# A change to a kernel

A Trainium2 kernel in Tile for eight cores. Each change is traced through the code before it is run; then its result is given, and at the end why.

## The inputs

From the reference program:

~~~python
kernel_name = 'mk_decoder_preln_d1_seqx_r4_e17f54'
~~~

The reference program's inputs, by name, type and shape, before any split over the cores:

~~~text
x: bfloat16 [4, 512, 512]
ctx_2048: bfloat16 [4, 512, 512]
L0_attn_wq: bfloat16 [512, 2048]
L0_attn_wk: bfloat16 [512, 512]
L0_attn_wv: bfloat16 [512, 512]
L0_attn_wo: bfloat16 [2048, 512]
L0_ffn_Wg: bfloat16 [512, 8]
L0_ffn_W1: bfloat16 [8, 512, 704]
L0_ffn_W3: bfloat16 [8, 512, 704]
L0_ffn_W2: bfloat16 [8, 704, 512]
L0_ffn_sw1: bfloat16 [512, 704]
L0_ffn_sw3: bfloat16 [512, 704]
L0_ffn_sw2: bfloat16 [704, 512]
~~~

## The kernel

This version passes the check below. Parts that the changes do not touch are left out, as marked.

~~~python
import numpy as np
import ml_dtypes
import concourse.bass as bass
from concourse import mybir
from concourse.masks import make_identity
from concourse.replica_groups import get_cc_xor_peer_info
from concourse.libnrt import logical_to_physical_core_id, get_dma_mask_from_physical, CoreAddress
F32 = mybir.dt.float32
BF = mybir.dt.bfloat16
I32 = mybir.dt.int32
U32 = mybir.dt.uint32
AF = mybir.ActivationFunctionType
ALU = mybir.AluOpType
AX = mybir.AxisListType
POOL = mybir.EngineType.Pool
SPLIT = 2.0 ** 20
SUBN = 1.5 * 2.0 ** 14
GRP = [list(range(8))]
PAIR = [[0, 1], [2, 3], [4, 5], [6, 7]]
MT = [128, 128, 128, 128, 96, 96]
MO = [0, 128, 256, 384, 512, 608]
def input_shard_spec():
    b = ("core_a", "core_b")
    a = ("core_a", "core_b", "hbm")
    return {
        "x": (b, None, None),
        "ctx_2048": (b, None, None),
# ... lines 28 to 30 left out
        "L0_attn_wo": ("hbm", None),
        "L0_ffn_W1": (a, None, None),
        "L0_ffn_W3": (a, None, None),
        "L0_ffn_W2": (a, None, None),
    }
def _rope_table():
    pos = np.arange(512, dtype=np.float32)
    fr = (10000.0 ** (-np.arange(0, 64, 2, dtype=np.float32) / 64)).astype(np.float32)
    th = np.outer(fr, pos).astype(np.float32)
    cs = np.stack([np.cos(th), np.sin(th)], 1)
    return np.tile(cs, (4, 1, 1)).astype(ml_dtypes.bfloat16)
class _InOrder:
    def __init__(self, tc, eng):
        self.tc, self.eng, self.on = tc, eng, False
    def __getattr__(self, name):
        fn = getattr(self.eng, name)
        def call(*a, **k):
            ins = fn(*a, **k)
            return self.tc.keep_in_program_order(ins) if self.on else ins
        return call
def kernel(tc, ins, outs):
    nc = tc.nc
    G, SP = nc.gpsimd, nc.sync
    T, S, V = _InOrder(tc, nc.tensor), _InOrder(tc, nc.scalar), _InOrder(tc, nc.vector)
    pid = nc.partition_id(engines=[mybir.EngineType.DVE])
    par = pid % 2
    with (
        tc.sbuf_pool(name="cst", bufs=1) as cst,
        tc.sbuf_pool(name="big", bufs=1) as big,
        tc.sbuf_pool(name="wrk", bufs=2) as wrk,
        tc.sbuf_pool(name="sml", bufs=4) as sml,
        tc.psum_pool(name="psA", bufs=2) as psA,
        tc.psum_pool(name="psB", bufs=2) as psB,
        tc.psum_pool(name="psC", bufs=2) as psC,
        tc.tile_pool(name="drm", bufs=1, space=bass.MemoryType.DRAM) as drm,
    ):
        xt = big.tile([128, 4, 512], BF, name="xt")
        xsrc = ins["x"][0].rearrange("(n p) d -> p n d", p=128)
        for t in range(4):
            SP.dma_start(out=xt[:, t], in_=xsrc[:, t])
        wk = big.tile([128, 4, 256], BF, name="wk")
        SP.dma_start(out=wk[:], in_=ins["L0_attn_wk"].rearrange("(n p) d -> p n d", p=128))
        cs = cst.tile([128, 2, 512], BF, name="cs")
        SP.dma_start(out=cs[:], in_=nc.inline_tensor(_rope_table(), name="ropetab")[:])
        wq = big.tile([128, 4, 1024], BF, name="wq", tag="wqsel")
        wqs = ins["L0_attn_wq"].rearrange("(n p) d -> p n d", p=128)
        for t in range(4):
            SP.dma_start(out=wq[:, t], in_=wqs[:, t])
        wv = big.tile([128, 4, 256], BF, name="wv")
        SP.dma_start(out=wv[:], in_=ins["L0_attn_wv"].rearrange("(n p) d -> p n d", p=128))
        cx = big.tile([128, 4, 512], BF, name="cx")
        SP.dma_start(out=cx[:], in_=ins["ctx_2048"][0].rearrange("(n p) d -> p n d", p=128))
        wo = big.tile([128, 8, 512], BF, name="wo")
        SP.dma_start(out=wo[:], in_=ins["L0_attn_wo"].rearrange("(n p) d -> p n d", p=128))
        wg = cst.tile([128, 4, 16], BF, name="wg")
        SP.dma_start(out=wg[:, :, 0:8], in_=ins["L0_ffn_Wg"].rearrange("(n p) d -> p n d", p=128))
        def load_ffn(nm, a1, a3, a2):
            w1 = big.tile([128, 4, 704], BF, name=nm + "1")
            SP.dma_start(out=w1[:], in_=a1.rearrange("(n p) d -> p n d", p=128))
            w3 = big.tile([128, 4, 704], BF, name=nm + "3")
            SP.dma_start(out=w3[:], in_=a3.rearrange("(n p) d -> p n d", p=128))
            w2 = big.tile([128, 6, 512], BF, name=nm + "2")
            SP.dma_start(out=w2[:, 0:4], in_=a2[0:512].rearrange("(n p) d -> p n d", p=128))
            SP.dma_start(out=w2[0:96, 4:6], in_=a2[512:704].rearrange("(n p) d -> p n d", p=96))
            return w1, w3, w2
        sw = load_ffn("sw", ins["L0_ffn_sw1"], ins["L0_ffn_sw3"], ins["L0_ffn_sw2"])
        ew = load_ffn("ew", ins["L0_ffn_W1"][0], ins["L0_ffn_W3"][0], ins["L0_ffn_W2"][0])
        ones = cst.tile([128, 512], BF, name="ones")
        V.memset(ones[:], 1.0)
        wrm = psC.tile([128, 512], F32, name="mm")
        for _ in range(17):
            T.matmul(wrm[:], lhsT=ones[:, 0:128], rhs=ones[:], start=True, stop=True)
        ident = cst.tile([128, 128], BF, name="ident")
        make_identity(nc, ident[:])
        vx = big.tile([128, 4, 4, 65], BF, name="vx")
        def rsqrt(y, var, n, eps=1e-5):
            vh = sml.tile([128, n], F32, name="vh%d" % n)
            V.tensor_scalar(vh[:], var, eps, 0.5, ALU.add, ALU.mult)
            V.tensor_scalar(y.bitcast(I32), vh[:].bitcast(I32), -0.5, float(0x5F3759DF - (1 << 22)), ALU.mult, ALU.add)
            for _ in range(2):
                t = sml.tile([128, n], F32, name="nt%d" % n)
                if n == 1:
                    V.scalar_tensor_tensor(t[:], y, vh[:], y, ALU.mult, ALU.mult)
# ... lines 114 to 116 left out
                V.scalar_tensor_tensor(y, t[:], 1.5, y, ALU.subtract, ALU.mult)
            return vh
        def ln_stats(src):
            st = sml.tile([128, 6], F32, name="st")
            V.bn_stats(st[:], src)
            mv = sml.tile([128, 2], F32, name="mv")
            V.bn_aggr(mv[:], st[:])
            return mv
        def transpose4(src, dst, both=True, pool=0):
            ps_, nm_ = ((psC, "mm"), (psB, "pv"), (psA, "big"))[pool]
            tp = ps_.tile([128, 4, 128], BF, name=nm_)
            for k in range(4):
                T.transpose(tp[:, k], src[:, k * 128:(k + 1) * 128], ident[:])
            if both == "act":
                S.copy(dst, tp[:])
            elif both:
                S.copy(dst[:, 0:2], tp[:, 0:2])
                V.tensor_copy(dst[:, 2:4], tp[:, 2:4])
            else:
                V.tensor_copy(dst, tp[:])
        def e4m3_round(q, d, a, b):
            V.scalar_tensor_tensor(d[:, a:b], q[:, a:b], SPLIT, q[:, a:b], ALU.mult, ALU.subtract)
            V.scalar_tensor_tensor(q[:, a:b], q[:, a:b], SPLIT, d[:, a:b], ALU.mult, ALU.subtract)
            V.tensor_scalar(q[:, a:b], q[:, a:b], SUBN, SUBN, ALU.add, ALU.subtract)
        xnT = big.tile([128, 4, 512], BF, name="xnT", tag="xnh")
        mv4 = cst.tile([128, 4, 2], F32, name="mv4")
        for t in range(4):
            st = sml.tile([128, 6], F32, name="st")
            V.bn_stats(st[:], xt[:, t])
            V.bn_aggr(mv4[:, t], st[:])
        eps = cst.tile([128, 1], F32, name="eps")
        G.memset(eps[:], 1e-5)
        rs4 = cst.tile([128, 4], F32, name="rs4")
        S.activation(rs4[:], mv4[:, :, 1], AF.Sqrt, bias=eps[:])
        V.reciprocal(rs4[:], rs4[:])
        for t in range(4):
            xn = wrk.tile([128, 512], BF, name="xn", bufs=4)
            V.tensor_scalar(xn[:], xt[:, t], mv4[:, t, 0:1], rs4[:, t:t + 1], ALU.subtract, ALU.mult)
            tp = (psC, psB)[t // 2].tile([128, 4, 128], BF, name=("mm", "pv")[t // 2])
# ... lines 156 to 158 left out
        def proj_rope(lhs, outA, outB):
            ps = psA.tile([128, 2, 512], F32, name="big")
            for hf in range(2):
                for k in range(4):
                    T.matmul(ps[:, hf], lhsT=lhs(k, hf), rhs=xnT[:, k], start=(k == 0), stop=(k == 3))
            ab = wrk.tile([128, 2, 512], BF, name="ab")
            S.copy(ab[:], ps[:])
            c = wrk.tile([128, 2, 512], BF, name="rc")
            s = wrk.tile([128, 2, 512], BF, name="rsn")
            V.tensor_mul(c[:], ab[:], cs[:, 0:1].to_broadcast([128, 2, 512]))
            V.tensor_mul(s[:], ab[:], cs[:, 1:2].to_broadcast([128, 2, 512]))
            V.tensor_sub(outA, c[:, 0], s[:, 1])
            V.tensor_add(outB, c[:, 1], s[:, 0])
        kAB = big.tile([128, 2, 512], BF, name="kAB", tag="kx")
        wkp = big.tile([128, 4, 2, 128], BF, name="wkp")
        wk5 = wk[:].rearrange("p k (g h d) -> p k g h d", g=4, h=2)
        for h in range(2):
            G.tensor_copy(wkp[:, :, h].rearrange("p k (g d) -> p k g d", g=4), wk5[:, :, :, h])
        identf = cst.tile([128, 128], F32, name="identf")
        iot8 = cst.tile([128, 8], F32, name="iot8")
        G.iota(iot8[:], pattern=[[1, 8]], base=0, channel_multiplier=0, allow_small_or_imprecise_dtypes=True)
        own1 = cst.tile([128, 1], F32, name="own1")
        V.tensor_copy(own1[:], iot8[:, bass.ds(par, 1)])
        own0 = cst.tile([128, 1], F32, name="own0")
        V.tensor_scalar(own0[:], own1[:], -1.0, 1.0, ALU.mult, ALU.add)
        V.tensor_copy(identf[:], ident[:])
        V.memset(wg[:, :, 8:9], 1.0 / 512.0)
        ca = cst.tile([128, 16], F32, name="ca")
        V.tensor_reduce(ca[:], cx[:].rearrange("p n (b k) -> p (n b) k", b=4), axis=AX.X, op=ALU.max,
                        apply_absolute_value=True)
        proj_rope(lambda k, hf: wkp[:, k, hf], kAB[:, 0], kAB[:, 1])
        qAB = big.tile([128, 2, 4, 512], BF, name="qAB", tag="qx")
        wqp = big.tile([128, 4, 8, 128], BF, name="wqp", tag="wqx")
        for k in range(4):
            (V.tensor_copy if k == 3 else G.tensor_copy)(
                wqp[:, k].rearrange("p c (g d) -> p c g d", g=4), wq[:, k].rearrange("p (g c d) -> p c g d", g=4, c=8))
        def q_mm(half, jp, ps, parts):
            for jj, hf in parts:
                for k in range(4):
                    T.matmul(ps[:, jj, hf], lhsT=wqp[:, k, 4 * jp + 2 * jj + hf], rhs=xnT[:, k, 256 * half:256 * half + 256],
                             start=(k == 0), stop=(k == 3))
        def q_rope(half, jp, ps):
            tk = slice(256 * half, 256 * half + 256)
            ab = wrk.tile([128, 2, 2, 256], BF, name="ab")
            S.copy(ab[:], ps[:])
            c = wrk.tile([128, 2, 2, 256], BF, name="rc")
            s = wrk.tile([128, 2, 2, 256], BF, name="rsn")
            for z, dst in ((0, c), (1, s)):
                V.tensor_mul(dst[:].rearrange("p j h t -> p (j h) t"), ab[:].rearrange("p j h t -> p (j h) t"),
                             cs[:, z, tk].unsqueeze(1).to_broadcast([128, 4, 256]))
            V.tensor_sub(qAB[:, 0, 2 * jp:2 * jp + 2, tk], c[:, :, 0], s[:, :, 1])
            V.tensor_add(qAB[:, 1, 2 * jp:2 * jp + 2, tk], c[:, :, 1], s[:, :, 0])
        HALVES = ((0, 0), (0, 1), (1, 0), (1, 1))
        T.on = S.on = V.on = True
        for half, jp in ((0, 0), (0, 1), (1, 0)):
            qp = psA.tile([128, 2, 2, 256], F32, name="big")
            q_mm(half, jp, qp, HALVES)
            q_rope(half, jp, qp)
        G.memset(vx[:, :, :, 64:65], 1.0)
        def v_proj(t):
            if True:
                ps = psC.tile([128, 256], F32, name="mm")
                for k in range(4):
                    T.matmul(ps[:], lhsT=xnT[:, k, t * 128:(t + 1) * 128], rhs=wv[:, k], start=(k == 0), stop=(k == 3))
                S.copy(vx[:, t, :, 0:64], ps[:].rearrange("p (g d) -> p g d", g=4))
        pts, ob, oTs = {}, {}, {}
        QI = {1: 0, 3: 1, 0: 2, 2: 3}
        rcs = cst.tile([128, 4, 16], F32, name="rcs")
        KBS = {qb: [qb] + list(range(qb)) for qb in range(4)}
        def scores(qb, kb, gp, warm=0, wide=True):
            if gp == 0:
                pts[qb, kb] = wrk.tile([128, 4, 4, 128], BF, name="pt", bufs=8)
            sp = psA.tile([128, 2, 512], F32, name="big")
            for _ in range(warm):
                T.matmul(sp[:, 0], lhsT=ones[:, 0:128], rhs=ones[:], start=True, stop=True)
            for gl in range(2 if wide else 0):
                r = slice(64 * gl, 64 * gl + 64)
                T.matmul(sp[:, gl], lhsT=k2[r, gp, kb * 128:(kb + 1) * 128], rhs=q2[r, gp, :, qb * 128:(qb + 1) * 128],
                         start=True, stop=True, tile_position=(64 * gl, 0))
            for hf in range(0 if wide else 2):
                for g in (2 * gp, 2 * gp + 1):
                    r = slice(32 * g, 32 * g + 32)
                    T.matmul(sp[:, g % 2], lhsT=kAB[r, hf, kb * 128:(kb + 1) * 128],
                             rhs=qAB[r, hf, :, qb * 128:(qb + 1) * 128], start=(hf == 0), stop=(hf == 1),
                             tile_position=(32 * g, 0))
            sl = pts[qb, kb][:, 2 * gp:2 * gp + 2]
            S.activation(sl.rearrange("p a j q -> p (a j q)"), sp[:].rearrange("p a q -> p (a q)"), AF.Exp, scale=0.125)
            if kb == qb:
                s8 = sl.rearrange("p a j q -> p (a j) q")
                with tc.high_priority():
                    G.affine_select(out=s8, in_=s8, compare_op=ALU.is_ge, fill=0.0, base=0,
                                    pattern=[[0, 8], [1, 128]], channel_multiplier=-1)
        def attn_pv(qb, *gs):
            if 0 in gs:
                ob[qb] = wrk.tile([128, 16, 64], BF, name="o", bufs=2)
            for g in gs:
                pv = psB.tile([128, 4, 65], F32, name="pv")
                for j in range(4):
                    for kb in KBS[qb]:
                        T.matmul(pv[:, j], lhsT=pts[qb, kb][:, g, j], rhs=vx[:, kb, g], start=(kb == qb), stop=(kb == KBS[qb][-1]))
                rc = rcs[:, QI[qb], 4 * g:4 * g + 4]
                V.reciprocal(rc, pv[:, :, 64])
                V.tensor_tensor(ob[qb][:, 4 * g:4 * g + 4], pv[:, :, 0:64], rc.unsqueeze(2).to_broadcast([128, 4, 64]), ALU.mult)
        def attn_tr(qb, *hs, both=False, pool=0):
            if 0 in hs:
                oTs[qb] = wrk.tile([128, 8, 128], BF, name="oT")
            o2 = ob[qb][:].rearrange("p h d -> p (h d)")
            for h in hs:
                transpose4(o2[:, 512 * h:512 * h + 512], oTs[qb][:, 4 * h:4 * h + 4], both=both, pool=pool)
        wps = {}
        def attn_wo(qb, *cs_, add=True, alloc=True):
            if 0 in cs_ and alloc:
                wps[qb] = psC.tile([128, 512], F32, name="mm")
            for c in cs_:
                T.matmul(wps[qb][:], lhsT=oTs[qb][:, c], rhs=wo[:, c], start=(c == 0), stop=(c == 7))
            if 7 in cs_:
                attn_fin({3: 0, 1: 0, 2: 1, 0: 1}[qb], {3: 0, 2: 0, 1: 1, 0: 1}[qb], wps[qb], add)
        part = [big.tile([128, 2, 512], BF, name=f"part{i}") for i in range(2)]
        acc = [big.tile([128, 512], F32, name=f"acc{i}") for i in range(2)]
        def attn_fin(i, slot, ps, add=True):
            S.copy(part[i][:, slot], ps[:])
            if add:
                attn_acc(i, slot, ps)
        def attn_acc(i, slot, ps):
            own = (own1, own0)[slot]
            if slot == 1:
                xo = xt[:].rearrange("p a d -> p (a d)")[:, bass.ds((par * 2 + (1 - i)) * 512, 512)]
                V.scalar_tensor_tensor(acc[i][:], ps[:], own[:], xo, ALU.mult, ALU.add)
            else:
                V.scalar_tensor_tensor(acc[i][:], ps[:], own[:], acc[i][:], ALU.mult, ALU.add)
        recvs = [big.tile([128, 512], BF, name=f"recv{i}") for i in range(2)]
        def exchange(i):
            recv = recvs[i]
            with tc.collective(replica_groups=GRP, shared_outs=[recv[:]], sems=1, alternate_barrier_sems=True) as cc:
                (r,) = cc.sems
                for arm in tc.SwitchCoreId([POOL], n=512):
                    p = get_cc_xor_peer_info(arm.logical, 1, node_id_4=arm.node_id_4)
                    cc.remote_dma(recv[:], part[i][:, arm.logical % 2], remote_sem=r, pid=p.peer_pid,
                                  routing_id=p.peer_routing_id, dma_engine_mask=p.peer_dma_mask)
                cc.wait_inc(r, 16, acquire=[recv[:]])
        x2 = big.tile([128, 2, 512], F32, name="x2")
        x3 = [big.tile([128, 512], BF, name=f"x3_{i}") for i in range(2)]
        x3T = big.tile([128, 4, 256], BF, name="x3T")
        rs3 = cst.tile([128, 2], F32, name="rs3")
        l8 = cst.tile([128, 2, 8], F32, name="l8")
        m8 = cst.tile([128, 2, 8], F32, name="m8")
        oh = cst.tile([128, 2, 8], BF, name="oh")
        xall = [big.tile([128, 8, 512], BF, name=f"xall{i}", tag=("wqx", "qx")[i]) for i in range(2)]
        ohall = cst.tile([128, 8, 16], BF, name="ohall")
        hS = big.tile([128, 6, 256], BF, name="hS")
        s2 = [dict(), dict()]
        def std_of(var):
            sd = sml.tile([128, 1], F32, name="sd")
            S.activation(sd[:], var, AF.Sqrt, bias=eps[:])
            return sd
        def s2_x1(i):
            x1 = wrk.tile([128, 512], F32, name="x1")
            (G, V)[i].tensor_tensor(x1[:], acc[i][:], recvs[i][:], ALU.add)
            s2[i]["x1"] = x1
        def s2_stats(i):
            s2[i]["mv"] = ln_stats(s2[i]["x1"][:])
        def s2_center(i):
# ... lines 321 to 324 left out
            xc = wrk.tile([128, 512], F32, name="xc", tag="rsn")
            V.tensor_scalar(xc[:], x1[:], mv[:, 0:1], None, ALU.subtract)
            am = sml.tile([128, 4], F32, name="am")
            cl = sml.tile([128, 1], F32, name="cl")
# ... lines 329 to 333 left out
        def s2_scale(i):
            am, cl, mv = s2[i]["am"], s2[i]["cl"], s2[i]["mv"]
            rs = sml.tile([128, 1], F32, name="rs")
            if not i:
                vh = rsqrt(rs[:], mv[:, 1:2], 1)
                V.tensor_scalar(cl[:], vh[:], rs[:], 2e-4, ALU.mult, ALU.mult)
            ainv = sml.tile([128, 4], F32, name="ainv")
            V.tensor_scalar(ainv[:], am[:], cl[:], 1.0 / 448.0, ALU.max, ALU.mult)
            asc = sml.tile([128, 4], F32, name="asc")
            V.reciprocal(asc[:], ainv[:])
            dsc = sml.tile([128, 4], F32, name="dsc")
            if not i:
                V.tensor_scalar(dsc[:], ainv[:], rs[:], None, ALU.mult)
            s2[i].update(ainv=ainv, asc=asc, rs=rs, dsc=dsc, dq=wrk.tile([128, 4, 128], BF, name="adq"))
        def s2_mul(i, *bs):
            xc, asc = s2[i]["xc"], s2[i]["asc"]
            for b in bs:
                xb = xc[:, b * 128:(b + 1) * 128]
                V.tensor_scalar(xb, xb, asc[:, b:b + 1], None, ALU.mult)
        def pin(ins):
            return tc.keep_in_program_order(ins)
        def s2_split(i, a, b):
            xc = s2[i]["xc"]
            c = wrk.tile([128, 512], F32, name="qc", tag="rc")
            d = wrk.tile([128, 512], F32, name="qd", tag="ab")
            V.tensor_scalar(c[:, a:b], xc[:, a:b], SPLIT + 1.0, None, ALU.mult)
            pin(G.tensor_tensor(d[:, a:b], c[:, a:b], xc[:, a:b], ALU.subtract))
            pin(G.tensor_tensor(xc[:, a:b], c[:, a:b], d[:, a:b], ALU.subtract))
        def s2_subn(i, a, b):
            xq = s2[i]["xc"][:, a:b]
            V.tensor_scalar(xq, xq, SUBN, SUBN, ALU.add, ALU.subtract)
        def s2_roundB():
            xc, asc = s2[1]["xc"], s2[1]["asc"]
            d = wrk.tile([128, 256], F32, name="qdl", tag="qdl", bufs=1)
            x4 = xc[:, 256:512].rearrange("p (b k) -> p b k", b=2)
            pin(G.tensor_tensor(x4, x4, asc[:, 2:4].unsqueeze(2).to_broadcast([128, 2, 128]), ALU.mult))
            s2_mul(1, 0, 1)
            s2_subn(0, 0, 512)
# ... lines 372 to 378 left out
            s2_deq(1, 0, 1)
            s2_dT(0, both=False)
            s2_lg(0)
            s2_xattn(0, 0, 1)
            s2_subn(1, 256, 512)
            s2_deq(1, 2, 3)
        def s2_x1b(i):
            x1b = wrk.tile([128, 512], BF, name="x1b")
            S.copy(x1b[:], s2[i]["x1"][:])
            s2[i]["x1b"] = x1b
        def s2_deq(i, *bs):
            dq, xc, dsc = s2[i]["dq"], s2[i]["xc"], s2[i]["dsc"]
            for b in bs:
                xb = xc[:, b * 128:(b + 1) * 128]
                if b < 3 + (1 - i):
                    S.activation(dq[:, b], xb, AF.Copy, scale=dsc[:, b:b + 1])
                else:
                    V.tensor_scalar(dq[:, b], xb, dsc[:, b:b + 1], None, ALU.mult)
        def s2_x1T(i):
            x1T = wrk.tile([128, 4, 128], BF, name="x1T")
            transpose4(s2[i]["x1b"][:], x1T[:], both="act")
            s2[i]["x1T"] = x1T
        def s2_dT(i, both=True):
            dT = wrk.tile([128, 4, 128], BF, name="dT")
            transpose4(s2[i]["dq"][:].rearrange("p b k -> p (b k)"), dT[:], both=both)
            s2[i]["dT"] = dT
        def s2_lg(i):
            x1T, dT = s2[i]["x1T"], s2[i]["dT"]
            lg = psB.tile([128, 16], F32, name="pv")
            for k in range(4):
                T.matmul(lg[:, 0:9], lhsT=x1T[:, k], rhs=wg[:, k, 0:9], start=(k == 0), stop=False)
            for k in range(4):
                T.matmul(lg[:, 0:9], lhsT=dT[:, k], rhs=gw[:, k, 0:9], start=False, stop=(k == 3))
            s2[i]["lg"] = lg
        def s2_xattn(i, *ks):
            if 0 in ks:
                s2[i]["ps"] = psC.tile([128, 512], F32, name="mm")
            ps = s2[i]["ps"]
            for k in ks:
                T.matmul(ps[:], lhsT=s2[i]["dT"][:, k], rhs=wT[:, k], start=(k == 0), stop=(k == 3))
        def s2_gates():
            nm = sml.tile([128, 2], F32, name="nm2")
            i8 = sml.tile([128, 2, 8], U32, name="i8")
            ixf = sml.tile([128, 2], F32, name="ixf")
            L = [(1 - i, s2[i]["lg"]) for i in range(2)]
# ... lines 424 to 434 left out
        def s2_x2(i):
            lt = 1 - i
            V.tensor_tensor(x2[:, lt], s2[i]["x1"][:], s2[i]["ps"][:], ALU.add)
        def s2_x3a(i):
            s2[i]["mv3"] = ln_stats(x2[:, 1 - i])
            s2[i]["sd3"] = std_of(s2[i]["mv3"][:, 1:2])
        def s2_x3b(i):
            lt, mv, sd = 1 - i, s2[i]["mv3"], s2[i]["sd3"]
            V.reciprocal(rs3[:, lt:lt + 1], sd[:])
            V.tensor_scalar(x3[lt][:], x2[:, lt], mv[:, 0:1], rs3[:, lt:lt + 1], ALU.subtract, ALU.mult)
        def warm(n, pool=0):
            wm = psB.tile([128, 1, 512], F32, name="pv") if pool else psA.tile([128, 2, 512], F32, name="big")
            for _ in range(n):
                T.matmul(wm[:, 0], lhsT=ones[:, 0:128], rhs=ones[:], start=True, stop=True)
        def s2_x3T(lt):
            transpose4(x3[lt][:], x3T[:, :, lt * 128:lt * 128 + 128], both="act")
        ustr = cst.tile([128, 128], BF, name="ustr")
# ... lines 452 to 454 left out
        em = cst.tile([128, 8], F32, name="em")
        V.tensor_reduce(em[:], identf[:].rearrange("p (t e) -> p e t", e=8), axis=AX.X, op=ALU.add)
        tpre = cst.tile([128, 16, 8], BF, name="tpre")
        V.tensor_copy(tpre[:], em[:].unsqueeze(1).to_broadcast([128, 16, 8]))
        G.affine_select(out=tpre[:], in_=tpre[:], compare_op=ALU.is_gt, fill=0.0, base=0,
                        pattern=[[8, 16], [0, 8]], channel_multiplier=-1)
        iot = cst.tile([128, 256], BF, name="iot")
        G.iota(iot[:], pattern=[[1, 256]], base=1, channel_multiplier=0, allow_small_or_imprecise_dtypes=True)
        GRPS = ((0, 4, 128), (4, 6, 96))
        def ffn_mm(w1, w3, rhs, cols, grp):
            m0, m1, w = GRPS[grp]
            pp = (psA.tile([128, 2, 4, 128], F32, name="big") if grp == 0 else
                  psB.tile([128, 2, 2, 128], F32, name="pv"))
            for a, ww in enumerate((w1, w3)):
                for m in range(m0, m1):
                    for k in range(4):
                        T.matmul(pp[0:w, a, m - m0], lhsT=ww[:, k, MO[m]:MO[m] + w], rhs=rhs[:, k, cols],
                                 start=(k == 0), stop=(k == 3))
            return pp
        def act_th(pp, grp):
            m0, m1, w = GRPS[grp]
            n = m1 - m0
            th = wrk.tile([128, 4, 128], F32, name="th", tag="ab")
            S.activation(th[0:w, 0:n], pp[0:w, 0, 0:n], AF.Tanh, scale=0.5)
            return th
        def act_u(th, pp, grp):
            m0, m1, w = GRPS[grp]
            n = m1 - m0
            u = wrk.tile([128, 4, 128], F32, name="sg", tag="rc")
            V.scalar_tensor_tensor(u[0:w, 0:n], th[0:w, 0:n], 1.0, pp[0:w, 0, 0:n], ALU.add, ALU.mult)
            return u
        def act_h(u, pp, hT, cols, grp):
            m0, m1, w = GRPS[grp]
            n = m1 - m0
            V.scalar_tensor_tensor(hT[0:w, m0:m1, cols], u[0:w, 0:n], 0.5, pp[0:w, 1, 0:n], ALU.mult, ALU.mult)
        def ffn_act(pp, hT, cols, grp):
            act_h(act_u(act_th(pp, grp), pp, grp), pp, hT, cols, grp)
        def ffn_up(w1, w3, rhs, hT, cols):
            for grp in range(2):
                ffn_act(ffn_mm(w1, w3, rhs, cols, grp), hT, cols, grp)
        def ffn_down(w2, hT, c):
            ps = psC.tile([128, 512], F32, name="mm")
            for m in range(6):
                T.matmul(ps[:], lhsT=hT[0:MT[m], m, c * 128:(c + 1) * 128], rhs=w2[0:MT[m], m], start=(m == 0), stop=(m == 5))
            return ps
        rt = {}
        def count():
            oha = ohall[:].rearrange("p r f -> p (r f)")
            ct = psB.tile([128, 128], F32, name="pv")
            T.matmul(ct[:], lhsT=oha, rhs=ones[:, 0:128], start=True, stop=True)
            cnt = cst.tile([128, 128], BF, name="cnt")
            S.copy(cnt[:], ct[:])
            pos = psB.tile([128, 16, 8], F32, name="pv")
            T.matmul(pos[:].rearrange("p t e -> p (t e)"), lhsT=ustr[:], rhs=oha, start=True, stop=False)
            T.matmul(pos[:].rearrange("p t e -> p (t e)"), lhsT=cnt[:], rhs=tpre[:].rearrange("p t e -> p (t e)"), start=False, stop=True)
            rt.update(pos=pos)
        def ranks():
            pos = rt["pos"]
            pm = cst.tile([128, 16], F32, name="pm")
            V.scalar_tensor_tensor(pm[:].unsqueeze(1), pos[:].rearrange("p t e -> p e t")[:, bass.ds(pid, 1)], 1.0,
                                   ohall[:].rearrange("p r (l e) -> p e (r l)", e=8)[:, bass.ds(pid, 1)], ALU.add, ALU.mult)
            po = cst.tile([128, 2, 8], F32, name="po")
            V.tensor_tensor(po[:].rearrange("p l e -> p (l e)"), pos[:].rearrange("p t e -> p (t e)")[:, bass.ds(pid * 16, 16)],
                            oh[:].rearrange("p l e -> p (l e)"), ALU.mult)
            rt.update(pm=pm, po=po)
        tokv = cst.tile([128, 16, 2], BF, name="tokv")
        G.iota(tokv[:, :, 0], pattern=[[0, 16]], base=0, channel_multiplier=1, allow_small_or_imprecise_dtypes=True)
        G.iota(tokv[:, :, 1], pattern=[[128, 16]], base=0, channel_multiplier=0, allow_small_or_imprecise_dtypes=True)
        GMAX = 1e26
        flags = {}
        def guard_ne(i):
            rr = rcs[:, 2 * i:2 * i + 2].rearrange("p a h -> p (a h)")
            cl = sml.tile([128, 32], F32, name="gcl")
            V.tensor_scalar(cl[:], rr, 1.0 / GMAX, GMAX, ALU.max, ALU.min)
            ne = sml.tile([128, 32], BF, name="gne")
            V.tensor_tensor(ne[:], cl[:], rr, ALU.not_equal)
            return ne
        def guard_flag(i, ne):
            cn = psB.tile([1, 32], F32, name="pv")
            T.matmul(cn[:], lhsT=ones[:, 0:1], rhs=ne[:], start=True, stop=True)
            fl = sml.tile([1, 1], I32, name="gfl")
            V.tensor_reduce(fl[:], cn[:], axis=AX.X, op=ALU.max)
            flags[i] = fl
        def exact_softmax(i):
            rv = nc.values_load(flags[i][0:1, 0:1], min_val=0, max_val=128)
            on = T.on
            T.on = S.on = V.on = False
            with tc.If(rv != 0):
                if i:
                    V.tensor_copy(s2[0]["x1"][:, 0:1], s2[0]["x1"][:, 0:1])
                go = wrk.tile([128, 1280], BF, name="go", tag="pt", bufs=8)
                scs = [wrk.tile([128, 512], F32, name="gsc", tag="pt", bufs=8) for _ in range(2)]
                pps = [wrk.tile([128, 2, 512], BF, name="gp", tag="pt", bufs=8) for _ in range(2)]
                for qb in (1 - i, 3 - i):
                    nk = (qb + 1) * 128
                    ob[qb] = go[:, 0:1024].rearrange("p (h d) -> p h d", h=16)
                    qj = go[:, 1024:1280].rearrange("p (a q) -> p a q", a=2)
                    with tc.For_i(0, 4, 1) as j:
                        V.tensor_copy(qj.unsqueeze(2), qAB[:, :, bass.ds(j, 1), qb * 128:(qb + 1) * 128])
                        for g in range(4):
                            r = slice(32 * g, 32 * g + 32)
                            sp = psA.tile([128, 512], F32, name="big")
                            for hf in range(2):
                                T.matmul(sp[:, 0:nk], lhsT=qj[r, hf],
                                         rhs=kAB[r, hf, 0:nk], start=(hf == 0), stop=(hf == 1), tile_position=(32 * g, 0))
                            sc, pp = scs[g % 2], pps[g % 2]
                            S.copy(sc[:, 0:nk], sp[:, 0:nk])
                            G.affine_select(out=sc[:, nk - 128:nk], in_=sc[:, nk - 128:nk], compare_op=ALU.is_ge,
                                            fill=-3e38, base=0, pattern=[[-1, 128]], channel_multiplier=1)
                            mx = sml.tile([128, 1], F32, name="gmx")
                            V.tensor_reduce(mx[:], sc[:, 0:nk], axis=AX.X, op=ALU.max)
                            V.tensor_scalar(mx[:], mx[:], -0.125, None, ALU.mult)
                            p, pT = pp[:, 0], pp[:, 1].rearrange("p (k q) -> p k q", k=4)
                            S.activation(p[:, 0:nk], sc[:, 0:nk], AF.Exp, bias=mx[:], scale=0.125)
                            tp = psA.tile([128, 4, 128], BF, name="big")
                            for kb in range(qb + 1):
                                T.transpose(tp[:, kb], p[:, kb * 128:(kb + 1) * 128], ident[:])
                            V.tensor_copy(pT[:, 0:qb + 1], tp[:, 0:qb + 1])
                            pv = psB.tile([128, 65], F32, name="pv")
                            for kb in range(qb + 1):
                                T.matmul(pv[:], lhsT=pT[:, kb], rhs=vx[:, kb, g], start=(kb == 0), stop=(kb == qb))
                            rc = sml.tile([128, 1], F32, name="grc")
                            V.reciprocal(rc[:], pv[:, 64:65])
                            V.tensor_scalar(ob[qb][:, bass.ds(j + 4 * g, 1)].rearrange("p a d -> p (a d)"), pv[:, 0:64], rc[:], None, ALU.mult)
                    attn_tr(qb, 0, 1)
                    attn_wo(qb, *range(8), add=(qb < 2), alloc=(qb < 2))
            T.on = S.on = V.on = on
        v_proj(0)
        v_proj(1)
        scores(1, 1, 0, wide=False)
        qp = psA.tile([128, 2, 2, 256], F32, name="big")
        q_mm(1, 1, qp, HALVES)
        q_rope(1, 1, qp)
        k2 = big.tile([128, 2, 512], BF, name="k2")
        q2 = big.tile([128, 2, 4, 512], BF, name="q2", tag="wqx")
        def widen(dst, src):
            for hf in range(2):
                for gp in range(2):
                    for gl in range(2):
                        g = 2 * gp + gl
                        SP.dma_start(out=dst[64 * gl + 32 * hf:64 * gl + 32 * hf + 32, gp], in_=src[32 * g:32 * g + 32, hf])
        widen(k2[:], kAB[:])
        for tk, j in ((0, 0), (0, 1), (1, 0), (1, 1)):
            ts, js = slice(256 * tk, 256 * tk + 256), slice(2 * j, 2 * j + 2)
            widen(q2[:, :, js, ts], qAB[:, :, js, ts])
        scores(1, 1, 1, wide=False)
        v_proj(2)
        scores(1, 0, 0, wide=False)
        v_proj(3)
        scores(1, 0, 1, wide=False)
        cps = psB.tile([16, 128], F32, name="pv")
        T.transpose(cps[:], ca[:], identf[:])
        cm = cst.tile([16, 1], F32, name="cm")
        V.tensor_reduce(cm[:], cps[:], axis=AX.X, op=ALU.max)
        cmb = cst.tile([16, 128], F32, name="cmb")
        V.tensor_copy(cmb[:], cm[:].to_broadcast([16, 128]))
        cwp = psB.tile([128, 8], F32, name="pv")
        for k in range(4):
            T.matmul(cwp[:], lhsT=ones[:, 0:128], rhs=wg[:, k, 0:8], start=(k == 0), stop=(k == 3))
        cw = cst.tile([128, 8], F32, name="cw")
        V.tensor_copy(cw[:], cwp[:])
        scores(3, 3, 0, 1, wide=False)
        scores(3, 3, 1, 1, wide=False)
        cps2 = psB.tile([128, 16], F32, name="pv")
        T.matmul(cps2[:], lhsT=cmb[:], rhs=identf[0:16, 0:16], start=True, stop=True)
        cinv = cst.tile([128, 16], F32, name="cinv")
        V.tensor_scalar(cinv[:], cps2[:], 1e-6, 1.0 / 448.0, ALU.max, ALU.mult)
        csc = cst.tile([128, 16], F32, name="csc")
        V.reciprocal(csc[:], cinv[:])
        wT = big.tile([128, 4, 512], BF, name="wT")
        cqa = big.tile([128, 4, 512], F32, name="cqa", tag="wqsel")
        cq, cdq = [], []
        for n in range(4):
            q = cqa[:, n]
            G.tensor_tensor(q.rearrange("p (b k) -> p b k", b=4), cx[:, n].rearrange("p (b k) -> p b k", b=4),
                            csc[:, n * 4:n * 4 + 4].unsqueeze(2).to_broadcast([128, 4, 128]), ALU.mult)
            cq.append(q)
        def ctx_round(n):
            d = wrk.tile([128, 512], F32, name="cd", tag="x1")
            e4m3_round(cq[n], d, 0, 512)
            dq = wrk.tile([128, 512], BF, name="cdq", bufs=4)
            G.tensor_tensor(dq[:].rearrange("p (b k) -> p b k", b=4), cq[n].rearrange("p (b k) -> p b k", b=4),
                            cinv[:, n * 4:n * 4 + 4].unsqueeze(2).to_broadcast([128, 4, 128]), ALU.mult)
            cdq.append(dq)
        attn_pv(1, 0, 1)
        scores(3, 0, 0)
        attn_pv(1, 2, 3)
        scores(3, 0, 1)
        attn_tr(1, 0)
        scores(3, 1, 0)
        attn_tr(1, 1)
        ctx_round(0)
        attn_wo(1, 0, 1)
        scores(3, 1, 1)
        attn_wo(1, 2, 3, 4)
        scores(3, 2, 0)
        ctx_round(1)
        attn_wo(1, 5, 6, 7)
        scores(3, 2, 1)
        scores(0, 0, 0, 1)
        ctx_round(2)
        attn_pv(3, 0)
        scores(0, 0, 1)
        attn_pv(3, 1)
        ctx_round(3)
        scores(2, 2, 0)
        attn_pv(3, 2)
        scores(2, 2, 1)
        attn_pv(3, 3)
        gne = guard_ne(0)
        scores(2, 0, 0)
        attn_tr(3, 0, 1)
        scores(2, 0, 1)
        guard_flag(0, gne)
        attn_wo(3, 0, 1, 2, 3)
        scores(2, 1, 0)
        attn_pv(0, 0, 1, 2, 3)
        attn_wo(3, 4, 5, 6, 7, add=False)
        scores(2, 1, 1)
        exact_softmax(0)
        exchange(0)
# ... lines 676 to 684 left out
        attn_tr(2, 0, both="act", pool=2)
        attn_wo(0, 4, 5, 6, 7, add=False)
        gne = guard_ne(1)
        attn_tr(2, 1, both="act", pool=2)
# ... lines 689 to 692 left out
        attn_wo(2, 2, 3)
        attn_wo(2, 4, 5, 6, 7, add=False)
        exact_softmax(1)
        exchange(1)
        one = sml.tile([128, 1], F32, name="one")
# ... lines 698 to 700 left out
        x4 = s2[0]["xc"][:].rearrange("p (b k) -> p b k", b=4)
        pin(G.tensor_tensor(x4, x4, s2[0]["asc"][:].unsqueeze(2).to_broadcast([128, 4, 128]), ALU.mult))
        attn_acc(1, 0, wps[2])
        s2_split(0, 0, 512)
# ... lines 705 to 709 left out
        gps = psB.tile([128, 4, 16], F32, name="pv")
# ... lines 711 to 713 left out
        gw = cst.tile([128, 4, 16], BF, name="gw")
# ... lines 715 to 732 left out
        x3all = drm.tile([2048, 512], BF, name="x3all")
        x3v = x3all[:].rearrange("(r s p) f -> s r p f", r=8, s=2)
        with tc.collective(replica_groups=GRP, shared_outs=[ohall[:], x3all[:]], sems=3,
                           alternate_barrier_sems=True) as cc:
            for r, dst, src, pat in zip(cc.sems, (ohall[:], x3v[1], x3v[0]),
                                        (oh[:].rearrange("p a e -> p (a e)"), x3[1][:], x3[0][:]), range(3)):
                if pat == 1:
# ... lines 740 to 744 left out
                if pat == 2:
                    f0 = ffn_mm(sw[0], sw[1], x3T, slice(128, 256), 0)
                    ranks()
                    s2_x3b(1)
                inc = cc.remote_dma_broadcast_einops(dst, src, remote_sem=r,
                                                     repeat="R p f -> S R p f" if pat else "R p f -> S p R f")
                cc.wait_inc(r, inc, acquire=[x3all[:] if pat else dst])
        c1 = slice(128, 256)
        def shared_down(lt):
            ps = ffn_down(sw[2], hS, lt)
            V.tensor_tensor(x2[:, lt], x2[:, lt], ps[:], ALU.add)
        pm, po = rt["pm"], rt["po"]
        sel = big.tile([128, 16, 256], BF, name="sel", tag="wqsel")
        c0 = slice(0, 128)
        f1 = ffn_mm(sw[0], sw[1], x3T, c1, 1)
        th0 = act_th(f0, 0)
        s2_x3T(0)
        ip = psC.tile([128, 2, 2], F32, name="mm")
        for t in range(16):
            (G.tensor_scalar if t % 4 == 2 else V.tensor_scalar)(sel[:, t], iot[:], pm[:, t:t + 1], None, ALU.is_equal)
            for c in range(2):
                T.matmul(ip[:, c], lhsT=sel[:, t, c * 128:(c + 1) * 128], rhs=tokv[:, t], start=(t == c == 0), stop=(t == 15 and c == 1))
        g1 = ffn_mm(sw[0], sw[1], x3T, c0, 1)
        th1 = act_th(f1, 1)
        u0 = act_u(th0, f0, 0)
        sidx = cst.tile([128, 2], U32, name="sidx")
        with nc.allow_low_precision(reason="integers below 2048"):
            V.tensor_reduce(sidx[:], ip[:], axis=AX.X, op=ALU.add)
        xg = big.tile([128, 2, 512], BF, name="xg")
        for c in range(2):
            G.indirect_dma_start(xg[:, c], None, x3all[:], bass.IndirectOffsetOnAxis(sidx[:, c:c + 1], 0))
        act_h(u0, f0, hS, c1, 0)
        for c in (1, 0):
            pin(G.memset(xall[c][:], 0.0))
        act_h(act_u(th1, f1, 1), f1, hS, c1, 1)
        ffn_act(g1, hS, c0, 1)
        g0 = ffn_mm(sw[0], sw[1], x3T, c0, 0)
        warm(5)
        xdT = big.tile([128, 4, 256], BF, name="xdT", tag="kx")
        transpose4(xg[:, 0], xdT[:, :, 0:128])
        ffn_act(g0, hS, c0, 0)
        hE = big.tile([128, 6, 256], BF, name="hE", tag="xnh")
        oeall = drm.tile([2048, 512], BF, name="oeall")
        oev = oeall[:].rearrange("(r s p) f -> s r p f", r=8, s=2)
        oe = [big.tile([128, 512], BF, name=f"oe{c}") for c in range(2)]
        with tc.collective(replica_groups=GRP, shared_outs=[oeall[:]], sems=1, alternate_barrier_sems=True) as cc:
            (r,) = cc.sems
            inc = 0
            cc_ = [slice(c * 128, c * 128 + 128) for c in range(2)]
            pp = [[None, None], [None, None]]
            for c, grp in ((0, 0), (0, 1), (1, 0), (1, 1)):
                pp[c][grp] = ffn_mm(ew[0], ew[1], xdT, cc_[c], grp)
                if c == grp == 0:
                    transpose4(xg[:, 1], xdT[:, :, 128:256])
                ffn_act(pp[c][grp], hE, cc_[c], grp)
                if c == 1:
                    ps = ffn_down(ew[2], hE, grp)
                    S.copy(oe[grp][:], ps[:])
                    inc += cc.remote_dma_broadcast_einops(oev[grp], oe[grp][:], remote_sem=r, repeat="R p f -> S R p f")
            shared_down(1)
            pn = cst.tile([128, 2], F32, name="pn")
            V.tensor_reduce(pn[:], po[:], axis=AX.X, op=ALU.add)
            ohf = cst.tile([128, 2, 8], F32, name="ohf")
            V.tensor_tensor(ohf[:], oh[:], iot8[:].unsqueeze(1).to_broadcast([128, 2, 8]), ALU.mult)
            en = cst.tile([128, 2], F32, name="en")
            V.tensor_reduce(en[:], ohf[:], axis=AX.X, op=ALU.add)
            kp = cst.tile([128, 2], F32, name="kp")
# ... lines 812 to 814 left out
            fidx = cst.tile([128, 2], U32, name="fidx")
            V.tensor_copy(fidx[:], pn[:])
            gk = cst.tile([128, 2], F32, name="gk")
            for lt in range(2):
                nm = sml.tile([128, 1], F32, name="gnm")
                V.scalar_tensor_tensor(nm[:], m8[:, lt, 0:1], -1.0, rs3[:, lt:lt + 1], ALU.mult, ALU.mult)
                e8 = sml.tile([128, 8], F32, name="e8")
                es = sml.tile([128, 1], F32, name="es")
                S.activation(e8[:], l8[:, lt], AF.Exp, bias=nm[:], scale=rs3[:, lt:lt + 1], accum_out=es[:])
                gt_ = sml.tile([128, 1], F32, name="gt_")
                V.reciprocal(gt_[:], es[:])
                V.tensor_tensor(gk[:, lt:lt + 1], gt_[:], kp[:, lt:lt + 1], ALU.mult)
            shared_down(0)
            T.on = S.on = V.on = False
            cc.wait_inc(r, inc, acquire=[oeall[:]])
        fin = big.tile([128, 2, 512], BF, name="fin")
        gt = big.tile([128, 2, 512], BF, name="gt")
        for c in (1, 0):
            G.indirect_dma_start(gt[:, c], None, oeall[:], bass.IndirectOffsetOnAxis(fidx[:, c:c + 1], 0))
            V.scalar_tensor_tensor(fin[:, c], gt[:, c], gk[:, c:c + 1], x2[:, c], ALU.mult, ALU.add)
        with tc.collective(replica_groups=GRP, shared_outs=[xall[0][:], xall[1][:]], sems=4, alternate_barrier_sems=True) as cc:
# ... lines 836 to 852 left out
        for c in (1, 0):
            SP.dma_start(out=od[c][:, 1:4], in_=xall[c][:, 1:4])
            S.dma_start(out=od[c][:, 4:8], in_=xall[c][:, 4:8])
~~~

## The check

Each version is built for the chip and then run in the instruction-level simulator with its race detector on. The run must end, and the outputs must be finite and agree with the reference within bounds. A version can fail by a data race, a semaphore race, a deadlock, NaN or inf, wrong values, a read of memory that it has not written, or a refusal by the build. The simulator fills memory that was never written with NaN and refuses most reads of bytes that still belong to an earlier tile. Tile gives a tile its slot at its first write; tiles of one tag take their slots in the order in which the code first writes them, while other ready work may be reordered; a deadlock over slots is found when the kernel is built. The race detector takes semaphore waits and drains, with what follows from them, as order. Queue order serves between TensorE's matmuls and transposes, except in the row-tile case below; on another engine it does not order a compute instruction's write after an earlier compute instruction's read, whatever the distance. It also counts as data races, when nothing orders them, two engines on one PSUM bank and 32-partition quadrant, reads included; two matmuls from different row tiles of one tiling mode into one bank and quadrant; and two Pool instructions in which different Q7 cores both read or both write the same 16 partitions, the cores being counted from each operand's start partition. A wait on an engine's compute instruction covers its earlier compute instructions. Most reads of SBUF or PSUM bytes last written under another tensor's name are refused, padding included.

## Change 1, to the kernel above

~~~diff
--- before.py
+++ after.py
@@ -52,6 +52,7 @@
     nc = tc.nc
     G, SP = nc.gpsimd, nc.sync
     T, S, V = _InOrder(tc, nc.tensor), _InOrder(tc, nc.scalar), _InOrder(tc, nc.vector)
+    pin = tc.keep_in_program_order
     pid = nc.partition_id(engines=[mybir.EngineType.DVE])
     par = pid % 2
     with (
@@ -86,15 +87,13 @@
         SP.dma_start(out=wg[:, :, 0:8], in_=ins["L0_ffn_Wg"].rearrange("(n p) d -> p n d", p=128))
         def load_ffn(nm, a1, a3, a2):
             w1 = big.tile([128, 4, 704], BF, name=nm + "1")
-            SP.dma_start(out=w1[:], in_=a1.rearrange("(n p) d -> p n d", p=128))
+            pin(SP.dma_start(out=w1[:], in_=a1.rearrange("(n p) d -> p n d", p=128)))
             w3 = big.tile([128, 4, 704], BF, name=nm + "3")
-            SP.dma_start(out=w3[:], in_=a3.rearrange("(n p) d -> p n d", p=128))
+            pin(SP.dma_start(out=w3[:], in_=a3.rearrange("(n p) d -> p n d", p=128)))
             w2 = big.tile([128, 6, 512], BF, name=nm + "2")
-            SP.dma_start(out=w2[:, 0:4], in_=a2[0:512].rearrange("(n p) d -> p n d", p=128))
-            SP.dma_start(out=w2[0:96, 4:6], in_=a2[512:704].rearrange("(n p) d -> p n d", p=96))
+            pin(SP.dma_start(out=w2[:, 0:4], in_=a2[0:512].rearrange("(n p) d -> p n d", p=128)))
+            pin(SP.dma_start(out=w2[0:96, 4:6], in_=a2[512:704].rearrange("(n p) d -> p n d", p=96)))
             return w1, w3, w2
-        sw = load_ffn("sw", ins["L0_ffn_sw1"], ins["L0_ffn_sw3"], ins["L0_ffn_sw2"])
-        ew = load_ffn("ew", ins["L0_ffn_W1"][0], ins["L0_ffn_W3"][0], ins["L0_ffn_W2"][0])
         ones = cst.tile([128, 512], BF, name="ones")
         V.memset(ones[:], 1.0)
         wrm = psC.tile([128, 512], F32, name="mm")
@@ -187,7 +186,7 @@
         V.tensor_reduce(ca[:], cx[:].rearrange("p n (b k) -> p (n b) k", b=4), axis=AX.X, op=ALU.max,
                         apply_absolute_value=True)
         proj_rope(lambda k, hf: wkp[:, k, hf], kAB[:, 0], kAB[:, 1])
-        qAB = big.tile([128, 2, 4, 512], BF, name="qAB", tag="qx")
+        qAB = big.tile([128, 2, 2, 4, 256], BF, name="qAB", tag="qx")
         wqp = big.tile([128, 4, 8, 128], BF, name="wqp", tag="wqx")
         for k in range(4):
             (V.tensor_copy if k == 3 else G.tensor_copy)(
@@ -206,8 +205,8 @@
             for z, dst in ((0, c), (1, s)):
                 V.tensor_mul(dst[:].rearrange("p j h t -> p (j h) t"), ab[:].rearrange("p j h t -> p (j h) t"),
                              cs[:, z, tk].unsqueeze(1).to_broadcast([128, 4, 256]))
-            V.tensor_sub(qAB[:, 0, 2 * jp:2 * jp + 2, tk], c[:, :, 0], s[:, :, 1])
-            V.tensor_add(qAB[:, 1, 2 * jp:2 * jp + 2, tk], c[:, :, 1], s[:, :, 0])
+            V.tensor_sub(qAB[:, 0, half, 2 * jp:2 * jp + 2], c[:, :, 0], s[:, :, 1])
+            V.tensor_add(qAB[:, 1, half, 2 * jp:2 * jp + 2], c[:, :, 1], s[:, :, 0])
         HALVES = ((0, 0), (0, 1), (1, 0), (1, 1))
         T.on = S.on = V.on = True
         for half, jp in ((0, 0), (0, 1), (1, 0)):
@@ -228,18 +227,19 @@
         def scores(qb, kb, gp, warm=0, wide=True):
             if gp == 0:
                 pts[qb, kb] = wrk.tile([128, 4, 4, 128], BF, name="pt", bufs=8)
+            qs = slice(qb % 2 * 128, qb % 2 * 128 + 128)
             sp = psA.tile([128, 2, 512], F32, name="big")
             for _ in range(warm):
                 T.matmul(sp[:, 0], lhsT=ones[:, 0:128], rhs=ones[:], start=True, stop=True)
             for gl in range(2 if wide else 0):
                 r = slice(64 * gl, 64 * gl + 64)
-                T.matmul(sp[:, gl], lhsT=k2[r, gp, kb * 128:(kb + 1) * 128], rhs=q2[r, gp, :, qb * 128:(qb + 1) * 128],
+                T.matmul(sp[:, gl], lhsT=k2[r, gp, kb * 128:(kb + 1) * 128], rhs=q2[r, gp, qb // 2, :, qs],
                          start=True, stop=True, tile_position=(64 * gl, 0))
             for hf in range(0 if wide else 2):
                 for g in (2 * gp, 2 * gp + 1):
                     r = slice(32 * g, 32 * g + 32)
                     T.matmul(sp[:, g % 2], lhsT=kAB[r, hf, kb * 128:(kb + 1) * 128],
-                             rhs=qAB[r, hf, :, qb * 128:(qb + 1) * 128], start=(hf == 0), stop=(hf == 1),
+                             rhs=qAB[r, hf, qb // 2, :, qs], start=(hf == 0), stop=(hf == 1),
                              tile_position=(32 * g, 0))
             sl = pts[qb, kb][:, 2 * gp:2 * gp + 2]
             S.activation(sl.rearrange("p a j q -> p (a j q)"), sp[:].rearrange("p a q -> p (a q)"), AF.Exp, scale=0.125)
@@ -350,8 +350,6 @@
             for b in bs:
                 xb = xc[:, b * 128:(b + 1) * 128]
                 V.tensor_scalar(xb, xb, asc[:, b:b + 1], None, ALU.mult)
-        def pin(ins):
-            return tc.keep_in_program_order(ins)
         def s2_split(i, a, b):
             xc = s2[i]["xc"]
             c = wrk.tile([128, 512], F32, name="qc", tag="rc")
@@ -550,7 +548,7 @@
                     ob[qb] = go[:, 0:1024].rearrange("p (h d) -> p h d", h=16)
                     qj = go[:, 1024:1280].rearrange("p (a q) -> p a q", a=2)
                     with tc.For_i(0, 4, 1) as j:
-                        V.tensor_copy(qj.unsqueeze(2), qAB[:, :, bass.ds(j, 1), qb * 128:(qb + 1) * 128])
+                        V.tensor_copy(qj.unsqueeze(2), qAB[:, :, qb // 2, bass.ds(j, 1), qb % 2 * 128:qb % 2 * 128 + 128])
                         for g in range(4):
                             r = slice(32 * g, 32 * g + 32)
                             sp = psA.tile([128, 512], F32, name="big")
@@ -586,18 +584,18 @@
         q_mm(1, 1, qp, HALVES)
         q_rope(1, 1, qp)
         k2 = big.tile([128, 2, 512], BF, name="k2")
-        q2 = big.tile([128, 2, 4, 512], BF, name="q2", tag="wqx")
+        q2 = big.tile([128, 2, 2, 4, 256], BF, name="q2", tag="wqx")
         def widen(dst, src):
-            for hf in range(2):
-                for gp in range(2):
-                    for gl in range(2):
-                        g = 2 * gp + gl
-                        SP.dma_start(out=dst[64 * gl + 32 * hf:64 * gl + 32 * hf + 32, gp], in_=src[32 * g:32 * g + 32, hf])
+            for gp in range(2):
+                for hf in range(2):
+                    pin(SP.dma_start(out=dst[:, gp].rearrange("(a h) t -> h a t", h=2)[hf],
+                                     in_=src[64 * gp:64 * gp + 64, hf]))
+        q2f, qABf = q2[:].rearrange("p g b j t -> p g (b j t)"), qAB[:].rearrange("p h b j t -> p h (b j t)")
         widen(k2[:], kAB[:])
-        for tk, j in ((0, 0), (0, 1), (1, 0), (1, 1)):
-            ts, js = slice(256 * tk, 256 * tk + 256), slice(2 * j, 2 * j + 2)
-            widen(q2[:, :, js, ts], qAB[:, :, js, ts])
-        scores(1, 1, 1, wide=False)
+        for ts in (slice(1024, 1536), slice(1536, 2048), slice(0, 1024)):
+            widen(q2f[:, :, ts], qABf[:, :, ts])
+        sw = load_ffn("sw", ins["L0_ffn_sw1"], ins["L0_ffn_sw3"], ins["L0_ffn_sw2"])
+        ew = load_ffn("ew", ins["L0_ffn_W1"][0], ins["L0_ffn_W3"][0], ins["L0_ffn_W2"][0])
         v_proj(2)
         scores(1, 0, 0, wide=False)
         v_proj(3)
@@ -637,9 +635,9 @@
                             cinv[:, n * 4:n * 4 + 4].unsqueeze(2).to_broadcast([128, 4, 128]), ALU.mult)
             cdq.append(dq)
         attn_pv(1, 0, 1)
-        scores(3, 0, 0)
+        scores(3, 0, 0, wide=False)
         attn_pv(1, 2, 3)
-        scores(3, 0, 1)
+        scores(3, 0, 1, wide=False)
         attn_tr(1, 0)
         scores(3, 1, 0)
         attn_tr(1, 1)
~~~

### Trace

1. The diff, hunk by hunk.
 - `pin = tc.keep_in_program_order` moves to the top of the kernel; the later `def pin` goes.
 - `load_ffn` pins its four SP DMAs. The `sw` and `ew` calls move behind the widen block. Tiles are in `big`, each with its own tag.
 - `qAB` becomes `[128, 2, 2, 4, 256]`, tag `qx`: half-head hf, token half, j, t.
 - `q_rope` writes `qAB[:, hf, half, 2*jp:2*jp+2]`.
 - `scores` gains `qs` and indexes token half `qb // 2` in `q2` and `qAB`.
 - `exact_softmax` reads `qAB` in the new layout.
 - `q2` becomes `[128, 2, 2, 4, 256]`, tag `wqx`. `widen` issues four DMAs per call instead of eight, with interleaved destination partitions.
 - In that same hunk the line `scores(1, 1, 1, wide=False)` is deleted.
 - `scores(3, 0, 0)` and `scores(3, 0, 1)` become `wide=False`.

2. Does `pin` exist wherever it is called? It is bound before `load_ffn`, `widen`, `s2_split` and the later `pin(G...)` lines. The call is the same as the deleted wrapper made.

3. Moving the loads: who reads `sw` and `ew` first? The first printed uses are `ffn_mm(sw[0], ...)` in the broadcast collective and `ffn_mm(ew[0], ...)` further on, both later than the assignment. Each tile has a slot of its own, so no slot cycle arises. The pinned SP sequence is widen k2, widen q2 in three pieces, then eight loads; its inputs come from `proj_rope` and `q_rope`, none of which reads an FFN weight. No cycle is visible there.

4. Layout of `qAB`. Bytes per partition: 2·2·4·256·2 = 8192; before, 2·4·512·2 = 8192. `q_rope(0,0)` writes half 0, j 0..1; `(0,1)` half 0, j 2..3; `(1,0)` half 1, j 0..1; `(1,1)` half 1, j 2..3. Each operand is [128, 2, 256], matching `c[:, :, 0]`. All four quarters are covered for both values of hf.

5. `scores` indices. qb = 0 gives half 0 and 0:128; qb = 1 half 0 and 128:256; qb = 2 half 1 and 0:128; qb = 3 half 1 and 128:256. Absolute token is 256·half + offset, which is qb·128 in all four cases. The moving operand is [32 or 64, 4, 128], 512 columns, into one bank `sp[:, g % 2]` or `sp[:, gl]`.

6. Does the interleaved `widen` keep the dot product? `dst[:, gp].rearrange("(a h) t -> h a t", h=2)[hf]` gives partitions 2a + hf, a = 0..63. The source is partition 64·gp + a. With a = 32·gl + i, the destination is 64·gl + 2i + hf, inside block gl.
 - First trip, gp = 0, hf = 0: source 0..63 goes to partitions 0, 2, ..., 126. Last, gp = 1, hf = 1: source 64..127 goes to 1, 3, ..., 127.
 - k2 and q2 take the same permutation, and the matmul sums over the 64 rows of a block, so the score is unchanged.
 - The partition step sits in dim 0. The Trainium skill's DMA page states the DGE takes the partition from dim 0 only, and the later dim here is contiguous inside the row.

7. Coverage of q2: `ts` is 1024:1536 (half 1, j 0..1), 1536:2048 (half 1, j 2..3), 0:1024 (half 0). Together 0:2048. The flattened views of `q2` and `qAB` both run (b j t), so positions agree. The slot of `wqx` passes from `wqp` to `q2` after `q_mm(1, 1, ...)`, the last reader of `wqp`, which is written earlier in the code.

8. `exact_softmax`: `qAB[:, :, qb // 2, bass.ds(j, 1), ...]` is [128, 2, 1, 128], the shape of `qj.unsqueeze(2)`.

9. `scores(3, 0, ·, wide=False)`: for gp = 0, hf = 0, groups 0 and 1 go to banks `sp[:, 0]` and `sp[:, 1]` from row tiles 0 and 32; hf = 1 repeats and accumulates. Different row tiles therefore write different banks, as in `scores(3, 3, 0, 1, wide=False)`. `kAB` and `qAB` are complete by then. The tile `pts[3, 0]` is still created at gp = 0 and filled by both calls.

10. The deleted line. Is `scores(1, 1, 1, ...)` issued anywhere else? The hunk counts 18 lines on each side, and the next hunk starts at 637 against 635, the same offset of two, so nothing was inserted between. The remaining qb = 1 calls are `scores(1, 1, 0, wide=False)`, `scores(1, 0, 0, wide=False)` and `scores(1, 0, 1, wide=False)`. The left-out lines near there start at 676, behind the use.

11. What did the missing call write? In `scores`, `sl = pts[qb, kb][:, 2 * gp:2 * gp + 2]`; for (1, 1, 1) that is `pts[1, 1][:, 2:4]`, written by the Exp activation and masked by `affine_select`. After the change only `[:, 0:2]` of that tile is written, by `scores(1, 1, 0)`.

12. Who reads it? `attn_pv(1, 2, 3)` has KBS[1] = [1, 0]. For g = 2, j = 0, kb = 1: `T.matmul(pv[:, j], lhsT=pts[1, 1][:, 2, 0], rhs=vx[:, 1, 2], start=True...)`. The same follows for g = 3, eight stationary loads in all, 128 columns each. `attn_pv(1, 0, 1)` reads only groups 0 and 1 and is sound.

13. What is in those bytes? `pts[1, 1]` is the first tile of tag `pt` (bufs=8); the other `pt` users, `go`, `gsc` and `gp`, are written in `exact_softmax`, later. The slot has no earlier occupant, so the bytes from element 1024 to 2047 of each partition were never written and hold the NaN fill.

14. Could the fallback rescue the result? `guard_ne(0)` inspects `rcs[:, 0:2]`, and QI[1] = 0, so a NaN reciprocal might raise the flag and let `exact_softmax(0)` recompute qb = 1. That would act only after the matmul has consumed unwritten bytes and NaN has gone through `pv`, `rc` and `ob[1]`. The check counts the read itself, so a later recomputation does not undo it.

15. Weighing: the layout, permutation and moved loads all close on printed lines. The read of `pts[1, 1][:, 2:4]` occurs on every schedule, and it comes before any output exists. The left-out lines do not bear on it. Forecast: failure at the `attn_pv(1, 2, 3)` matmuls through a read of never-written SBUF, with NaN in the intermediates as its other possible face.

Verdict before the run: it reads memory that it has not written, or goes out of bounds (chance of passing: 3 in 100).

### Result

The version read memory that it had not written, or went out of bounds.

~~~text
concourse.bass_interp.WorkerFailure: Worker process crashed during simulation: 1 (exit code 1), 2 (exit code 1), 3 (exit code 1), 4 (exit code 1), 5 (exit code 1), 6 (exit code 1), 7 (exit code 1), 8 (exit code 1)
Worker 1 raised RuntimeError: Attempt to read data for sbuf tensor pt_377 (id: 74) accessed memory that's uninitialized
(The other workers' errors are in this exception's `raised`, and on stderr.)
~~~

## Trying a fix

Steps 10 to 13 found this fault: the deleted `scores(1, 1, 1, wide=False)` was the only writer of `pts[1, 1][:, 2:4]`. The message's uninitialized sbuf tensor `pt_377` bears the name `pt` of those tiles, and all 8 workers stop. A repair has to issue that call again before `attn_pv(1, 2, 3)`.

~~~diff
--- before.py
+++ after.py
@@ -597,4 +597,5 @@
         sw = load_ffn("sw", ins["L0_ffn_sw1"], ins["L0_ffn_sw3"], ins["L0_ffn_sw2"])
         ew = load_ffn("ew", ins["L0_ffn_W1"][0], ins["L0_ffn_W3"][0], ins["L0_ffn_W2"][0])
+        scores(1, 1, 1, wide=False)
         v_proj(2)
         scores(1, 0, 0, wide=False)
~~~

The restored call stands where it stood, behind the widen block, and fills groups 2 and 3 of `pts[1, 1]` through row tiles 64 and 96, one bank each. It adds no tile, and every other (qb, kb) pair keeps both its calls. The remaining risk lies in what the first fault hid: the interleaved `widen` destinations, the pinned SP order with the moved loads, and the new `qAB` layout in left-out lines. The trace found each of these sound. Chance of passing: 88 in 100.

The patched version passed the check.

The run confirms the cause: with the call back, all checks pass. Not run on a chip. The patch cures the fault and gives up nothing of the change but the deletion of that line. Its other hunks passed together, none alone. Two forecast sentences are false: "It adds no tile", since `scores` takes one more `sp` tile from `psA`; and "The trace found each of these sound", since no step looked at `qAB` in left-out lines.

## Why change 1 failed

The check's own rule decides the case: a matmul's read of SBUF that was never written is refused, whatever a later recomputation would do. Before the change, the call directly behind the widen block filled the second half of the tile ahead of `attn_pv(1, 2, 3)`.

A chip would be harmed too (not run): by the code, the exponentials of the diagonal block for groups 2 and 3 would be whatever SBUF held.

The trace in hindsight. The forecast was right. Steps 10 to 12 decided it, and all three recount.

Step 13 lists "the other `pt` users, `go`, `gsc` and `gp`" and leaves out the remaining score tiles: ten `pts` tiles share the tag's eight slots. The conclusion stands, because `pts[1, 1]` is written first.

Since the patched version adds only the missing call and passes, the new `qAB` and `q2` layout, the interleaved `widen`, the pinned loads and the narrow `scores(3, 0, ...)` hold together in the simulator; none was run alone. Step 14's remark that a NaN might raise the flag is a guess no run tested; its point that the fallback comes after the read holds by the printed order.

To carry over. When a rewritten block swallows a call that fills part of a tile, list that tile's remaining writers slice by slice and compare them with every later read, here gp = 0 and gp = 1 against groups 0 to 3.
